# A change to a kernel

A Trainium2 kernel in raw Bass. Each change is traced through the code before it is run; then its result is given, and at the end why.

## The inputs

From the reference program:

~~~python
kernel_name = 'mk_seq_preln_d1_jaxref_r4_e9fa6a'
~~~

The reference program's inputs, by name, type and shape:

~~~text
L0_attn_x: float32 [2, 2048, 256]
L0_attn_Wq: float32 [256, 256]
L0_attn_bq: float32 [256]
L0_attn_Wk: float32 [256, 256]
L0_attn_bk: float32 [256]
L0_attn_Wv: float32 [256, 256]
L0_attn_bv: float32 [256]
L0_attn_Wo: float32 [256, 256]
L0_attn_bo: float32 [256]
L0_ffn_rW1: float32 [256, 512]
L0_ffn_rb1: float32 [512]
L0_ffn_rW2: float32 [512, 4]
L0_ffn_rb2: float32 [4]
L0_ffn_We1: float32 [4, 256, 1024]
L0_ffn_be1: float32 [4, 1024]
L0_ffn_We2: float32 [4, 1024, 256]
L0_ffn_be2: float32 [4, 256]
~~~

## The kernel

This version passes the check below. Parts that the changes do not touch are left out, as marked.

~~~python
from contextlib import ExitStack
import numpy as np
import concourse.bass as bass
from concourse import mybir
F32 = mybir.dt.float32
F32R = mybir.dt.float32r
BF16 = mybir.dt.bfloat16
ALU = mybir.AluOpType
ACT = mybir.ActivationFunctionType
AXIS = mybir.AxisListType
I32 = mybir.dt.int32
U32 = mybir.dt.uint32
P = 128
BATCH, SEQ, DIM = 2, 2048, 256
HEADS = 16
HD = DIM // HEADS
TOKENS = BATCH * SEQ
TILES = TOKENS // P
BT = 4
BLOCK = BT * P
BLOCKS = TOKENS // BLOCK
BPS = SEQ // BLOCK
ST = SEQ // P
KD = DIM // P
NHEADS = BATCH * HEADS
EXPERTS, HIDDEN, RHID = 4, 1024, 512
MH = HIDDEN // P
MR = RHID // P
# ... lines 29 to 32 left out
STACK = HD * len(Q_ROWS)
SROWS = STACK + PIECES
ROW_TILES = 2
ROW_TILE = P // ROW_TILES
SPLIT = SEQ // ROW_TILES
# ... lines 38 to 44 left out
PER_TOKEN = 2
SLOTS = 512
ST_TILES = SLOTS // P
MOE_TILES = PER_TOKEN * TOKENS // SLOTS + EXPERTS - 1
REGION = TOKENS
XS_ROWS = EXPERTS * REGION + SLOTS
GATE_AT, ID_AT, ROW = DIM, DIM + EXPERTS, DIM + 8
# ... lines 52 to 57 stand in the diff
    with engine.Fori(0, pairs - 1) as i:
        body(i, False)
    body(pairs - 1, True)
def wait_apart(engine, count, sem, value, held, held_value):
# ... lines 62 to 67 left out
def load_stack(sp, dram, which, rows, stack, n, split, signal):
    for h in range(ROW_TILES):
        toks = slice(h * SPLIT, (h + 1) * SPLIT) if split else slice(0, SEQ)
# ... lines 71 to 81 left out
    def sb(name, shape, dt=F32):
        return ctx.enter_context(nc.sbuf_tensor(name, shape, dt))
    def sem(name):
        return ctx.enter_context(nc.semaphore(name))
    x_sb, v_sb, ident, max_q, max_k = (keep[n] for n in ("x", "v", "ident", "max_q0", "max_k0"))
# ... lines 87 to 96 left out
    psum = ctx.enter_context(nc.psum_tensor("psum_project", [P, 8, BLOCK], F32))
# ... lines 98 to 100 left out
    ident_in, weights_in, biases_in, pool_set = sem("ident_in"), sem("weights_in"), sem("biases_in"), sem("pool_set")
# ... lines 102 to 113 left out
    block = ctx.enter_context(nc.Block())
# ... lines 115 to 152 left out
    def _(pool):
        nc.gpsimd.memset(half[:], -0.5).then_inc(pool_set, 1)
        nc.gpsimd.memset(v_sb[:, :, 0, :], 0.0).then_inc(pool_set, 1)
        nc.gpsimd.memset(v_sb[:, :, ST + 1, :], 0.0).then_inc(pool_set, 1)
        pool.wait_ge(pool_set, 3)
        with pool.Fori(0, pairs) as i:
            for u in range(2):
                pool.wait_ge(var_ready, 2 * i + u + 1)
                nc.gpsimd.tensor_tensor(rstd[u][:], var[u][:], half[:], ALU.pow).then_inc(rstd_ready, 1)
    @block.vector
    def _(dve):
        count = dve.alloc_register("project_count")
# ... lines 165 to 228 left out
        def transposes(n, u):
            pe.wait_ge(xn_ready, n + 1)
            if not (isinstance(n, int) and n == 0):
                pe.wait_ge(xnT_ready, n)
            for k in range(KD):
                for t in range(BT):
                    last = nc.tensor.transpose(ps_t[:, k, t * P:(t + 1) * P],
                                               xn[u][:, t, k * P:(k + 1) * P], ident[:])
            last.then_inc(t_ready, 1)
# ... lines 238 to 257 left out
def attend(nc, ctx, dram, keep):
    def sb(name, shape, dt=F32):
        return ctx.enter_context(nc.sbuf_tensor(name, shape, dt))
    def sem(name):
        return ctx.enter_context(nc.semaphore(name))
    x_sb, v_sb, o_sb, ident = (keep[n] for n in ("x", "v", "o", "ident"))
# ... lines 264 to 282 left out
    psum = ctx.enter_context(nc.psum_tensor("psum_attend", [P, 8, BLOCK], F32))
# ... lines 284 to 289 left out
    CHUNKS = (0, 2, 1, 3)
# ... lines 291 to 293 left out
    def unit(n, kb, c, ends=False):
        after = (kb > HEADS_AT + 1) + (kb > SHIFT_AT + 1 and not ends)
# ... lines 296 to 305 left out
    PARTS = 2
# ... lines 307 to 310 left out
    w_stored, pads_in = keep["w_stored"], keep["pads_in"]
# ... lines 312 to 337 left out
    block = ctx.enter_context(nc.Block())
# ... lines 339 to 396 left out
        def stage(n, u):
            nc.gpsimd.tensor_copy(v_ones[u][:, :, 0:HD], v_sb[:, ds(n, 1), 1:ST + 1, :].squeeze(1)
                                  ).then_inc(v_in, 1)
        def add_bias(b):
            for vb in range(VB):
                pool.wait_ge(v_copied, VB * b + vb + 1)
                nc.gpsimd.tensor_tensor(v_tiles(b, vb), v_tiles(b, vb),
                                        bias_v[:].rearrange("p (o h d) -> p o h d", o=1, d=HD)
                                        .broadcast_to([P, 2, HEADS, HD]), ALU.add).then_inc(v_biased, 1)
# ... lines 406 to 558 left out
    def _(pe):
        count = pe.alloc_register("attend_count")
# ... lines 561 to 627 left out
        def body(i, last):
            for u in range(2):
# ... lines 630 to 632 left out
                for kb in range(ST):
# ... lines 634 to 661 left out
                    if kb == SHIFT_AT and not ends:
                        wait_bank(shift_unit(n))
                        wait_apart(pe, count, shift_ready, n + 2, ones_set, POOL_SET)
                        transpose_shift(bank_of(shift_unit(n))[0:PIECES * ST, 0:P]).then_inc(s_ready, 1)
# ... lines 666 to 672 stand in the diff
        return ctx.enter_context(nc.semaphore(name))
    x_sb, v_sb, o_sb, ident, jump = (keep[n] for n in ("x", "v", "o", "ident", "jump"))
    w_o, w_r1_hi, w_r1_lo, w_r2, b_r1 = (keep[n] for n in ("w_o", "w_r1_hi", "w_r1_lo", "w_r2", "b_r1"))
    chosen, table = keep["chosen"], keep["table"]
# ... lines 677 to 679 left out
    o_st = sb("o_st", [P, BT, DIM])
    v_st = sb("v_st", [P, BT, DIM])
    v_halo = sb("v_halo", [P, DIM])
    attnT = sb("attnT", [P, KD, BLOCK])
# ... lines 684 to 688 left out
    xT_hi, xT_lo = (sb(n, [P, KD, BLOCK], F32R) for n in ("route_xT_hi", "route_xT_lo"))
# ... lines 690 to 692 left out
    before = sb("before", [P, 2, EXPERTS, EXPERTS])
# ... lines 694 to 697 left out
    regions, full_tiles, tile_at, expert_at, tile_slots = (numbers[:, int(a):int(b)] for a, b in zip(cuts, cuts[1:]))
# ... lines 699 to 712 left out
    count = sb("count", [P, EXPERTS])
    over = sb("over", [P, EXPERTS, STEPS])
    tiles_of = sb("tiles_of", [P, EXPERTS])
    earlier = sb("earlier", [P, EXPERTS, EXPERTS])
    first_tile = sb("first_tile", [P, EXPERTS])
    reached = sb("reached", [P, MOE_TILES, EXPERTS + 1])
    shift_of = sb("shift_of", [P, EXPERTS])
    by_expert = sb("by_expert", [P, MOE_TILES, EXPERTS])
    start_of = sb("start_of", [P, MOE_TILES])
    expert_of = sb("expert_of", [P, MOE_TILES])
    psum = ctx.enter_context(nc.psum_tensor("psum_route", [P, 8, BLOCK], F32))
# ... lines 724 to 731 left out
    a_ready = [sem(f"a_ready{m}") for m in range(KD)]
    a_copied = [sem(f"a_copied{m}") for m in range(KD)]
    o_ready, residual = sem("o_ready"), sem("residual")
    stat_step, var_ready, rstd_ready = sem("stat_step"), sem("route_var"), sem("route_rstd")
    xn_ready, t_ready, hi_ready, lo_ready = (sem(n) for n in ("route_xn", "route_t", "hi_ready", "lo_ready"))
    r_ready = [sem(f"r_ready{m}") for m in range(MR)]
    rh_ready = [sem(f"rh_ready{m}") for m in range(MR)]
# ... lines 739 to 748 stand in the diff
            return dram[name].rearrange(pattern, o=1).partition_broadcast(P)
        def load_band(i):
            if i > 0:
                sp.wait_ge(a_ready[KD - 1], i)
            sp.dma_start(band[:], dram["band"][i % BPS]).then_inc(band_in, 16)
# ... lines 754 to 760 stand in the diff
                         (numbers[:], all_partitions("numbers", "(o n) -> o n")),
                         (ids[:], dram["ids"]), (counting[:], dram["counting"])):
            sp.dma_start(dst, src).then_inc(consts_in, 16)
        for i in range(1, BLOCKS):
# ... lines 765 to 773 stand in the diff
        for u in range(XROWS):
            nc.gpsimd.memset(xrow[u][:, :, ID_AT:ROW], 0.0).then_inc(half_set, 1)
        pool.wait_ge(half_set, SETS)
        def invert(i):
            pool.wait_ge(var_ready, i + 1)
            nc.gpsimd.tensor_tensor(rstd[:], var[:], half[:], ALU.pow).then_inc(rstd_ready, 1)
        def scatter(i):
            if i == 0:
                pool.wait_ge(keep["pads_in"], 16 * (NHEADS + 1))
            pool.wait_ge(slot_ready, i + 1)
            for c in range(PER_TOKEN):
                for t in range(BT):
                    at = slot_at[i % 2][:, c * BT + t:c * BT + t + 1]
                    nc.gpsimd.indirect_dma_start(dram["xs"], bass.IndirectOffsetOnAxis(ap=at, axis=0),
                                                 xrow[i % XROWS][:, t, :], None).then_inc(scattered[i % 2], 16)
        invert(0)
        for i in range(BLOCKS):
            if i + 1 < BLOCKS:
# ... lines 792 to 799 stand in the diff
            heads, kt = (i // BPS) * HEADS, (i % BPS) * BT
            if i > 0:
                act.wait_ge(a_ready[KD - 1], i)
            def tiles(src, at, n):
# ... lines 804 to 821 left out
        def exponentials(i):
            act.wait_ge(shifted, i + 1)
            nc.scalar.activation(prob[:], below_top[:], ACT.Exp).then_inc(exp_ready, 1)
        for i in range(3):
            stage(i)
# ... lines 827 to 833 stand in the diff
                                     ).then_inc(rh_ready[m], 1)
            if i + 1 < BLOCKS:
                copy_hi(i + 1)
            act.wait_ge(lg_ready, i + 1)
            nc.scalar.activation(logitsT[:], ps_r[0], ACT.Copy).then_inc(lg_copied, 1)
            if i >= 1:
                exponentials(i - 1)
# ... lines 841 to 854 stand in the diff
        def small(instruction):
            instruction.then_inc(gate_step, 1)
            done[0] += 1
            dve.wait_ge(gate_step, done[0])
        def read_logits(i):
# ... lines 860 to 866 stand in the diff
            nc.vector.tensor_tensor(below_top[:], logits[:], top[:].unsqueeze(2).broadcast_to(per_token), ALU.subtract
# ... lines 868 to 880 left out
        def weigh(i):
            dve.wait_ge(exp_ready, i + 1)
            small(nc.vector.tensor_reduce(top[:], prob[:], axis=AXIS.X, op=ALU.add))
            small(nc.vector.reciprocal(top[:], top[:]))
            small(nc.vector.tensor_tensor(prob[:], prob[:], top[:].unsqueeze(2).broadcast_to(per_token), ALU.mult))
            small(nc.vector.tensor_tensor(xrow[i % XROWS][:, :, GATE_AT:GATE_AT + EXPERTS], prob[:], mask[:],
                                          ALU.mult))
        def give_slots(i):
# ... lines 889 to 892 left out
            nc.vector.tensor_tensor(free_slot[:], ps_total, before_block, ALU.add).then_inc(place_read, 1)
            dve.wait_ge(place_read, i + 1)
            small(nc.vector.tensor_tensor(picked[:], pick[:], place[:].unsqueeze(1).broadcast_to(per_pick), ALU.mult))
            small(nc.vector.tensor_reduce(slot[:], picked[:], axis=AXIS.X, op=ALU.add))
# ... lines 897 to 927 stand in the diff
            dve.wait_ge(o_ready, i + 1)
            nc.vector.tensor_tensor(x_sb[:, tiles, :].rearrange("p t f -> p (t f)"),
                                    ps_w.rearrange("p b f -> p (b f)"),
                                    x_sb[:, tiles, :].rearrange("p t f -> p (t f)"), ALU.add).then_inc(residual, 1)
# ... lines 932 to 943 left out
            if i >= XROWS:
                dve.wait_ge(scattered[i % 2], 16 * SCATTERS * (i // 2 - 1))
            nc.vector.tensor_copy(row[:, :, ID_AT], ids[:, tiles])
            dve.wait_ge(rstd_ready, i + 1)
            for t in range(BT):
# ... lines 949 to 954 stand in the diff
            nc.vector.tensor_tensor(xT_lo[:], ps_t, xT_hi[:].bitcast(F32), ALU.subtract).then_inc(lo_ready, 1)
            if i >= 2:
                give_slots(i - 2)
            if i + 1 < BLOCKS:
# ... lines 959 to 973 stand in the diff
            pe.wait_ge(band_in, 16 * (i + 1))
            pe.wait_ge(staged, i + 1)
            if i >= 4:
                pe.wait_ge(place_read, i - 3)
# ... lines 978 to 1004 left out
        def transposes(i):
            pe.wait_ge(xn_ready, i + 1)
            if i > 0:
                pe.wait_ge(lo_ready, i)
            for k in range(KD):
                for t in range(BT):
                    last = nc.tensor.transpose(ps_t[:, k, t * P:(t + 1) * P],
                                               xrow[i % XROWS][:, t, k * P:(k + 1) * P], ident[:])
            last.then_inc(t_ready, 1)
# ... lines 1014 to 1041 left out
        def count_slots(i):
# ... lines 1043 to 1051 left out
            for t in range(BT):
# ... lines 1053 to 1058 stand in the diff
        for i in range(BLOCKS):
# ... lines 1060 to 1064 left out
            if i + 1 < BLOCKS:
                projection(i + 1)
            if i >= 1:
# ... lines 1068 to 1312 stand in the diff
            return whole.enter_context(nc.sbuf_tensor(name, shape, dt))
        def sem(name):
            return whole.enter_context(nc.semaphore(name))
# ... lines 1316 to 1323 stand in the diff
        dram["xs"] = nc.dram_tensor("xs", (XS_ROWS, ROW), F32, kind="Internal").ap()
        with ExitStack() as tokens:
            def token_sb(name, shape, dt=F32):
                return tokens.enter_context(nc.sbuf_tensor(name, shape, dt))
# ... lines 1328 to 1332 left out
            with ExitStack() as heads:
                def head_sb(name, shape, dt=F32):
                    return heads.enter_context(nc.sbuf_tensor(name, shape, dt))
# ... lines 1336 to 1340 left out
                keep["bias_v"] = head_sb("bias_v", [P, DIM])
                keep["xnT"] = keep["o"][:, 1:NHEADS + 1].rearrange("p (b k h) t d -> p b k (h t d)", b=BLOCKS, k=KD)
                for stage in (project, attend):
# ... lines 1344 to 1354 stand in the diff
    k = np.where(np.abs(d) <= WINDOW, np.exp(-d ** 2 / np.float32(2.0 * LOCAL_STRENGTH ** 2)), np.float32(0))
    k = k / (k.sum(-1, keepdims=True, dtype=np.float32) + np.float32(EPS))
    k = (np.float32(1.0 - JUMP) * k).astype(np.float32)
# ... lines 1358 to 1370 left out
def kernel(**inputs):
# ... lines 1372 to 1382 left out
    be = np.zeros((EXPERTS, P, MH + DIM), np.float32)
# ... lines 1384 to 1405 left out
    dram = {n: nc.dram_tensor(f"in_{n}", v.shape, mybir.dt.from_np(v.dtype), kind="ExternalInput").ap()
            for n, v in arrays.items()}
    dram["out"] = nc.dram_tensor("out", (TOKENS, DIM), F32, kind="ExternalOutput").ap()
# ... lines 1409 to 1411 left out
~~~

## The check

Each version is built for the chip and then run in the instruction-level simulator with its race detector on. The run must end, and the outputs must be finite and agree with the reference within bounds. A version can fail by a data race, a semaphore race, a deadlock, NaN or inf, wrong values, a read of memory that it has not written, or a refusal by the build. The simulator fills memory that was never written with NaN and refuses most reads of bytes that still belong to an earlier tile. The race detector takes semaphore waits and drains, with what follows from them, as order. Queue order serves between TensorE's matmuls and transposes, except in the row-tile case below; on another engine it does not order a compute instruction's write after an earlier compute instruction's read, whatever the distance. It also counts as data races, when nothing orders them, two engines on one PSUM bank and 32-partition quadrant, reads included; two matmuls from different row tiles of one tiling mode into one bank and quadrant; and two Pool instructions in which different Q7 cores both read or both write the same 16 partitions, the cores being counted from each operand's start partition. A wait on an engine's compute instruction covers its earlier compute instructions. Most reads of SBUF or PSUM bytes last written under another tensor's name are refused, padding included.

## Change 1, to the kernel above

~~~diff
--- before.py
+++ after.py
@@ -52,6 +52,8 @@
 CHUNK = 512
 W_CHUNKS = 2 * DIM * HIDDEN // (P * CHUNK)
 STEPS = TOKENS // SLOTS - 1
+EARLY = PER_TOKEN * SEQ // SLOTS - EXPERTS + 1
+LATE = MOE_TILES - EARLY
 def ds(start, size):
     return bass.ds(start, size)
 def twice(engine, pairs, body):
@@ -666,7 +668,7 @@
         twice(pe, pairs, body)
         pe.wait_ge(o_copied, NHEADS + 1)
         transpose_heads(ps_tr).then_inc(last_tr, 1)
-def route(nc, ctx, dram, keep, block):
+def route_and_experts(nc, ctx, dram, keep, block):
     def sb(name, shape, dt=F32):
         return ctx.enter_context(nc.sbuf_tensor(name, shape, dt))
     def sem(name):
@@ -739,10 +741,48 @@
     lg_ready, lg_copied, lg_tr, lg_read = (sem(n) for n in ("lg_ready", "lg_copied", "lg_tr", "lg_read"))
     gate_step, shifted, exp_ready, mask_ready = (sem(n) for n in ("gate_step", "shifted", "exp_ready", "mask_ready"))
     place_ready, place_read, slot_ready = sem("place_ready"), sem("place_read"), sem("slot_ready")
-    scattered, residual_out, first_weights, table_ready = (
-        keep[n] for n in ("scattered", "residual_out", "first_weights", "table_ready"))
     CONSTS, SETS = 5, 1 + XROWS
     SCATTERS = PER_TOKEN * BT
+    HALF = BLOCKS // BATCH
+    scattered = [sem(f"scattered{u}") for u in range(2)]
+    residual_out = [sem(f"residual_out{h}") for h in range(BATCH)]
+    table_ready = sem("table_ready")
+    LAG, PS_H, H, HALVES = 2, 2, 2, 4
+    TURN = 4
+    w = keep["w"]
+    x_at = x_sb[:].rearrange("p t f -> p (t f)")
+    ends = np.cumsum([0, BT * ROW, BT * ROW, SLOTS, SLOTS, MH + DIM, MH + DIM])
+    xs0, xs1, h0, h1, biases0, biases1 = (x_at[:, int(a):int(b)] for a, b in zip(ends, ends[1:]))
+    xs = [part.rearrange("p (t f) -> p t f", f=ROW) for part in (xs0, xs1)]
+    h, biases = [h0, h1], [biases0, biases1]
+    y = [x_sb[:, HALF * BT:HALF * BT + BT, :], attnT[:].rearrange("p k (a f) -> p (k a) f", f=DIM)]
+    rows = [o_st, v_st]
+    h_hi = [sb(f"h_hi{c}", [P, SLOTS], F32R)[:] for c in range(HALVES)]
+    h_lo = [sb(f"h_lo{c}", [P, SLOTS], F32R)[:] for c in range(HALVES)]
+    xT_hi0 = keep["w_end"][:, 0:KD * SLOTS].rearrange("p (k n) -> p k n", k=KD)
+    xT = [(xT_hi0, sb("xT_lo0", [P, KD, SLOTS], F32R)[:]), (xT_hi[:], xT_lo[:])]
+    gates = [sb(f"gates{u}", [P, BT, EXPERTS]) for u in range(2)]
+    gate = [sb(f"gate{u}", [P, BT]) for u in range(2)]
+    token = [sb(f"token{u}", [P, BT], U32) for u in range(2)]
+    full = sb("full", [P, EXPERTS])
+    first_full = sb("first_full", [P, EXPERTS])
+    taken = sb("taken", [P, EXPERTS])
+    ps_x = psum[:, 2:4, :]
+    ps_h = [psum[:, 4 + c, :] for c in range(PS_H)]
+    ps_y = [psum[:, 6:8, :], psum[:, 0:2, :]]
+    xs_in = [sem(f"xs_in{u}") for u in range(2)]
+    biases_in = [sem(f"biases_in{u}") for u in range(2)]
+    w1_in = [sem(f"w1_in{u}") for u in range(2)]
+    w2_in = [sem(f"w2_in{u}") for u in range(2)]
+    x_tr, x_hi, x_lo = sem("x_tr"), sem("x_hi"), sem("x_lo")
+    prepared, prep_step = sem("prepared"), sem("prep_step")
+    h_ready, gelu_done, h_hi_ready, h_lo_ready, h_used = (
+        sem(n) for n in ("h_ready", "gelu_done", "h_hi_ready", "h_lo_ready", "h_used"))
+    y_read, y_gated, y_summed = (sem(n) for n in ("y_read", "y_gated", "y_summed"))
+    gathered, out_stored = sem("gathered"), sem("out_stored")
+    W1 = W_CHUNKS // 2
+    ROUNDS = HALF // 2
+    LAST_LOGITS, LAST_GATES, LAST_SLOTS, LATE_TABLE = 0, 1, 3, 4
     @block.sync
     def _(sp):
         def all_partitions(name, pattern):
@@ -754,7 +794,7 @@
         def store_residual(i):
             sp.wait_ge(residual, i + 1)
             sp.dma_start(dram["out"].rearrange("(n p) f -> p n f", p=P)[:, i * BT:(i + 1) * BT, :],
-                         x_sb[:, i * BT:(i + 1) * BT, :]).then_inc(residual_out, 16)
+                         x_sb[:, i * BT:(i + 1) * BT, :]).then_inc(residual_out[i // HALF], 16)
         load_band(0)
         for dst, src in ((b_r2[:], all_partitions("rb2", "(o e) -> o e")),
                          (before[:], all_partitions("before", "(o c) e j -> o c e j")),
@@ -765,9 +805,42 @@
             load_band(i)
             store_residual(i - 1)
         sp.wait_ge(staged, BLOCKS)
-        sp.dma_start(keep["w"][0][:].bitcast(F32), dram["w_split"][0:W_CHUNKS].rearrange("c p s f -> p c s f")
-                     ).then_inc(first_weights, 16)
+        def load_tile(i):
+            u = i % 2
+            if i == 0:
+                sp.wait_ge(residual_out[0], 16 * HALF)
+                sp.wait_ge(table_ready, 1)
+                for parity in range(2):
+                    sp.wait_ge(scattered[parity], 16 * SCATTERS * ROUNDS)
+            elif i == EARLY:
+                sp.wait_ge(table_ready, 2)
+                for parity in range(2):
+                    sp.wait_ge(scattered[parity], 16 * SCATTERS * BLOCKS // 2)
+            start = sp.value_load(table[0:1, 0, i:i + 1], min_val=0, max_val=EXPERTS * REGION)
+            expert = sp.value_load(table[0:1, 1, i:i + 1], min_val=0, max_val=EXPERTS - 1)
+            if i >= 2:
+                sp.wait_ge(x_tr, i - 1)
+                sp.wait_ge(prepared, i - 1)
+            sp.dma_start(xs[u], dram["xs"][ds(start, SLOTS), :].rearrange("(t p) f -> p t f", p=P)
+                         ).then_inc(xs_in[u], 16)
+            if i >= 2:
+                sp.wait_ge(h_ready, MH * (i - 1))
+            sp.dma_start(w[u][:, 0:W1].bitcast(F32),
+                         dram["w_split"][ds(expert * W_CHUNKS, W1)].rearrange("c p s f -> p c s f")
+                         ).then_inc(w1_in[u], 16)
+            if i >= 2:
+                sp.wait_ge(h_used, MH * (i - 1))
+            sp.dma_start(w[u][:, W1:].bitcast(F32),
+                         dram["w_split"][ds(expert * W_CHUNKS + W1, W_CHUNKS - W1)].rearrange("c p s f -> p c s f")
+                         ).then_inc(w2_in[u], 16)
+            if i >= 2:
+                sp.wait_ge(gelu_done, MH * (i - 1))
+                sp.wait_ge(y_read, i - 1)
+            sp.dma_start(biases[u], dram["be"][ds(expert, 1)].squeeze(0)).then_inc(biases_in[u], 16)
+        load_tile(0)
         store_residual(BLOCKS - 1)
+        for i in range(1, MOE_TILES):
+            load_tile(i)
     @block.gpsimd
     def _(pool):
         nc.gpsimd.memset(half[:], -0.5).then_inc(half_set, 1)
@@ -792,8 +865,36 @@
                 invert(i + 1)
             if i >= 2:
                 scatter(i - 2)
-        for i in range(BLOCKS - 2, BLOCKS):
-            scatter(i)
+        scatter(BLOCKS - 2)
+        def gather_rows(i):
+            u = i % 2
+            pool.wait_ge(prepared, i + 1)
+            if i == 0:
+                pool.wait_ge(residual_out[0], 16 * HALF)
+                pool.wait_ge(a_ready[KD - 1], BLOCKS)
+            else:
+                pool.wait_ge(out_stored, 16 * BT * i)
+            if i == EARLY:
+                pool.wait_ge(residual_out[1], 16 * HALF)
+            for t in range(BT):
+                nc.gpsimd.indirect_dma_start(rows[u][:, t, :], None, dram["out"],
+                                             bass.IndirectOffsetOnAxis(ap=token[u][:, t:t + 1], axis=0),
+                                             bounds_check=TOKENS - 1, oob_is_err=False).then_inc(gathered, 16)
+        def store_rows(i):
+            u = i % 2
+            pool.wait_ge(y_summed, i + 1)
+            for t in range(BT):
+                nc.gpsimd.indirect_dma_start(dram["out"],
+                                             bass.IndirectOffsetOnAxis(ap=token[u][:, t:t + 1], axis=0),
+                                             y[u][:, t, :], None,
+                                             bounds_check=TOKENS - 1, oob_is_err=False).then_inc(out_stored, 16)
+        gather_rows(0)
+        scatter(BLOCKS - 1)
+        store_rows(0)
+        for i in range(1, MOE_TILES):
+            gather_rows(i)
+            store_rows(i)
+        pool.wait_ge(out_stored, 16 * BT * MOE_TILES)
     @block.scalar
     def _(act):
         def stage(i):
@@ -827,7 +928,16 @@
             copy_heads(i)
             if i == 1:
                 copy_hi(0)
+        def split_x(i):
+            act.wait_ge(x_tr, i + 1)
+            if i == 1:
+                act.wait_ge(r_ready[MR - 1], BLOCKS)
+            if i >= 2:
+                act.wait_ge(h_ready, MH * (i - 1))
+            nc.scalar.activation(xT[i % 2][0], ps_x, ACT.Copy).then_inc(x_hi, 1)
         for i in range(BLOCKS):
+            if i == BLOCKS - 1:
+                split_x(0)
             for m in range(MR):
                 act.wait_ge(r_ready[m], i + 1)
                 nc.scalar.activation(rh[:, m, :], ps_r[m % 2], ACT.Gelu, bias=b_r1[:, m:m + 1]
@@ -841,14 +951,29 @@
             if i + 3 < BLOCKS:
                 stage(i + 3)
                 copy_heads(i + 3)
-        exponentials(BLOCKS - 1)
+        def gelu(i, m):
+            s = MH * i + m
+            act.wait_ge(h_ready, s + 1)
+            if s < H:
+                act.wait_ge(residual_out[0], 16 * HALF)
+            else:
+                act.wait_ge(h_lo_ready, s - H + 1)
+            nc.scalar.activation(h[m % H], ps_h[m % PS_H], ACT.Gelu, bias=biases[i % 2][:, m:m + 1]
+                                 ).then_inc(gelu_done, 1)
+        for i in range(MOE_TILES):
+            act.wait_ge(biases_in[i % 2], 16 * (i // 2 + 1))
+            for m in range(MH):
+                if m == TURN + LAG and i + 1 < MOE_TILES:
+                    split_x(i + 1)
+                gelu(i, m)
+                if i == 0 and m == LAST_GATES:
+                    exponentials(BLOCKS - 1)
     @block.vector
     def _(dve):
         done = [0]
         per_token = [P, BT, EXPERTS]
         versus = [P, BT, EXPERTS, EXPERTS]
         per_pick = [P, PER_TOKEN, BT, EXPERTS]
-        per_tile = [P, MOE_TILES, EXPERTS]
         pairwise = [P, EXPERTS, EXPERTS]
         dve.wait_ge(half_set, SETS)
         dve.wait_ge(consts_in, 16 * CONSTS)
@@ -860,7 +985,7 @@
             dve.wait_ge(lg_tr, i + 1)
             nc.vector.tensor_reduce(logits[:], ps_r[1].rearrange("p (c j e) -> p c e j", c=BT, j=MR)[:, :, 0:EXPERTS, :],
                                     axis=AXIS.X, op=ALU.add).then_inc(lg_read, 1)
-        def gate(i):
+        def choose(i):
             dve.wait_ge(lg_read, i + 1)
             small(nc.vector.tensor_tensor(logits[:], logits[:], b_r2[:].unsqueeze(1).broadcast_to(per_token), ALU.add))
             small(nc.vector.tensor_reduce(top[:], logits[:], axis=AXIS.X, op=ALU.max))
@@ -897,31 +1022,48 @@
             if i >= 2:
                 dve.wait_ge(scattered[i % 2], 16 * SCATTERS * (i // 2))
             nc.vector.tensor_copy(slot_at[i % 2][:], slot[:].rearrange("p c t -> p (c t)")).then_inc(slot_ready, 1)
-        def tabulate():
+        def list_tiles(first_of, first, n, taken_of):
+            per_tile = [P, n, EXPERTS]
+            upto, pick_of, by = reached[:, 0:n], chosen[:, first:first + n], by_expert[:, 0:n]
+            starts, experts_of = start_of[:, 0:n], expert_of[:, 0:n]
+            small(nc.vector.memset(upto, 0.0))
+            small(nc.vector.tensor_tensor(upto[:, :, 0:EXPERTS], tile_at[:, 0:n].unsqueeze(2).broadcast_to(per_tile),
+                                          first_of.unsqueeze(1).broadcast_to(per_tile), ALU.is_ge))
+            small(nc.vector.tensor_tensor(pick_of, upto[:, :, 0:EXPERTS], upto[:, :, 1:EXPERTS + 1], ALU.subtract))
+            if taken_of is None:
+                small(nc.vector.scalar_tensor_tensor(shift_of[:], first_of, -float(SLOTS), regions, ALU.mult, ALU.add))
+            else:
+                small(nc.vector.tensor_tensor(shift_of[:], taken_of, first_of, ALU.subtract))
+                small(nc.vector.scalar_tensor_tensor(shift_of[:], shift_of[:], float(SLOTS), regions, ALU.mult, ALU.add))
+            small(nc.vector.tensor_tensor(by, pick_of, shift_of[:].unsqueeze(1).broadcast_to(per_tile), ALU.mult))
+            small(nc.vector.tensor_reduce(starts, by, axis=AXIS.X, op=ALU.add))
+            small(nc.vector.tensor_tensor(starts, starts, tile_slots[:, 0:n], ALU.add))
+            small(nc.vector.tensor_scalar_min(starts, starts, float(EXPERTS * REGION)))
+            small(nc.vector.tensor_copy(table[:, 0, first:first + n], starts))
+            small(nc.vector.tensor_tensor(by, pick_of, expert_at.unsqueeze(1).broadcast_to(per_tile), ALU.mult))
+            small(nc.vector.tensor_reduce(experts_of, by, axis=AXIS.X, op=ALU.add))
+            nc.vector.tensor_copy(table[:, 1, first:first + n], experts_of).then_inc(table_ready, 1)
+        def sum_earlier(out, tiles):
+            small(nc.vector.tensor_tensor(earlier[:], before[:, 1], tiles.unsqueeze(1).broadcast_to(pairwise), ALU.mult))
+            small(nc.vector.tensor_reduce(out, earlier[:], axis=AXIS.X, op=ALU.add))
+        def count_tiles(out, op):
+            per_step = [P, EXPERTS, STEPS]
             small(nc.vector.tensor_tensor(count[:], free_slot[:], regions, ALU.subtract))
-            small(nc.vector.tensor_tensor(over[:], count[:].unsqueeze(2).broadcast_to([P, EXPERTS, STEPS]),
-                                          full_tiles.unsqueeze(1).broadcast_to([P, EXPERTS, STEPS]), ALU.is_gt))
-            small(nc.vector.tensor_reduce(tiles_of[:], over[:], axis=AXIS.X, op=ALU.add))
-            small(nc.vector.tensor_scalar_add(tiles_of[:], tiles_of[:], 1.0))
-            small(nc.vector.tensor_tensor(earlier[:], before[:, 1], tiles_of[:].unsqueeze(1).broadcast_to(pairwise),
-                                          ALU.mult))
-            small(nc.vector.tensor_reduce(first_tile[:], earlier[:], axis=AXIS.X, op=ALU.add))
-            small(nc.vector.memset(reached[:], 0.0))
-            small(nc.vector.tensor_tensor(reached[:, :, 0:EXPERTS], tile_at.unsqueeze(2).broadcast_to(per_tile),
-                                          first_tile[:].unsqueeze(1).broadcast_to(per_tile), ALU.is_ge))
-            small(nc.vector.tensor_tensor(chosen[:], reached[:, :, 0:EXPERTS], reached[:, :, 1:EXPERTS + 1],
-                                          ALU.subtract))
-            small(nc.vector.scalar_tensor_tensor(shift_of[:], first_tile[:], -float(SLOTS), regions, ALU.mult, ALU.add))
-            small(nc.vector.tensor_tensor(by_expert[:], chosen[:], shift_of[:].unsqueeze(1).broadcast_to(per_tile),
-                                          ALU.mult))
-            small(nc.vector.tensor_reduce(start_of[:], by_expert[:], axis=AXIS.X, op=ALU.add))
-            small(nc.vector.tensor_tensor(start_of[:], start_of[:], tile_slots, ALU.add))
-            small(nc.vector.tensor_scalar_min(start_of[:], start_of[:], float(EXPERTS * REGION)))
-            small(nc.vector.tensor_copy(table[:, 0, :], start_of[:]))
-            small(nc.vector.tensor_tensor(by_expert[:], chosen[:], expert_at.unsqueeze(1).broadcast_to(per_tile),
-                                          ALU.mult))
-            small(nc.vector.tensor_reduce(expert_of[:], by_expert[:], axis=AXIS.X, op=ALU.add))
-            nc.vector.tensor_copy(table[:, 1, :], expert_of[:]).then_inc(table_ready, 1)
+            small(nc.vector.tensor_tensor(over[:], count[:].unsqueeze(2).broadcast_to(per_step),
+                                          full_tiles.unsqueeze(1).broadcast_to(per_step), op))
+            small(nc.vector.tensor_reduce(out, over[:], axis=AXIS.X, op=ALU.add))
+        def list_early():
+            count_tiles(full[:], ALU.is_ge)
+            sum_earlier(first_full[:], full[:])
+            list_tiles(first_full[:], 0, EARLY, None)
+            small(nc.vector.tensor_scalar(taken[:], first_full[:], -1.0, float(EARLY), ALU.mult, ALU.add))
+            small(nc.vector.tensor_scalar_max(taken[:], taken[:], 0.0))
+            small(nc.vector.tensor_tensor(taken[:], taken[:], full[:], ALU.min))
+        def list_late():
+            count_tiles(tiles_of[:], ALU.is_gt)
+            small(nc.vector.scalar_tensor_tensor(tiles_of[:], tiles_of[:], 1.0, taken[:], ALU.add, ALU.subtract))
+            sum_earlier(first_tile[:], tiles_of[:])
+            list_tiles(first_tile[:], EARLY, LATE, taken[:])
         def normalise(i):
             tiles = slice(i * BT, (i + 1) * BT)
             row = xrow[i % XROWS]
@@ -949,6 +1091,51 @@
                 last = nc.vector.tensor_scalar(row[:, t, 0:DIM], x_sb[:, i * BT + t, :],
                                                mv[:, t, 0:1], rstd[:, t:t + 1], ALU.subtract, ALU.mult)
             last.then_inc(xn_ready, 1)
+        def split_x(i):
+            dve.wait_ge(x_hi, i + 1)
+            hi, lo = xT[i % 2]
+            nc.vector.tensor_tensor(lo, ps_x, hi.bitcast(F32), ALU.subtract).then_inc(x_lo, 1)
+        def prepare(i):
+            u = i % 2
+            dve.wait_ge(xs_in[u], 16 * (i // 2 + 1))
+            nc.vector.tensor_tensor(gates[u][:], xs[u][:, :, GATE_AT:GATE_AT + EXPERTS],
+                                    chosen[:, i].unsqueeze(1).broadcast_to([P, BT, EXPERTS]), ALU.mult
+                                    ).then_inc(prep_step, 1)
+            if i >= 2:
+                dve.wait_ge(out_stored, 16 * BT * (i - 1))
+            dve.wait_ge(prep_step, 2 * i + 1)
+            nc.vector.tensor_reduce(gate[u][:], gates[u][:], axis=AXIS.X, op=ALU.add).then_inc(prep_step, 1)
+            nc.vector.tensor_copy(token[u][:], xs[u][:, :, ID_AT]).then_inc(prepared, 1)
+        def halves(i, m):
+            s = MH * i + m
+            if s >= HALVES:
+                dve.wait_ge(h_used, s - HALVES + 1)
+            dve.wait_ge(gelu_done, s + 1)
+            nc.vector.tensor_copy(h_hi[m % HALVES], h[m % H]).then_inc(h_hi_ready, 1)
+            dve.wait_ge(h_hi_ready, s + 1)
+            nc.vector.tensor_tensor(h_lo[m % HALVES], h[m % H], h_hi[m % HALVES].bitcast(F32),
+                                    ALU.subtract).then_inc(h_lo_ready, 1)
+        def add_bias(i):
+            u = i % 2
+            dve.wait_ge(h_used, MH * (i + 1))
+            if i == 0:
+                dve.wait_ge(residual_out[1], 16 * HALF)
+            elif i >= 2:
+                dve.wait_ge(out_stored, 16 * BT * (i - 1))
+            nc.vector.tensor_tensor(y[u], ps_y[u].rearrange("p b (t f) -> p (b t) f", f=DIM),
+                                    biases[u][:, MH:].unsqueeze(1).broadcast_to([P, BT, DIM]), ALU.add
+                                    ).then_inc(y_read, 1)
+        def weigh_rows(i):
+            u = i % 2
+            dve.wait_ge(y_read, i + 1)
+            dve.wait_ge(prep_step, 2 * i + 2)
+            nc.vector.tensor_tensor(y[u], y[u], gate[u][:].unsqueeze(2).broadcast_to([P, BT, DIM]), ALU.mult
+                                    ).then_inc(y_gated, 1)
+        def accumulate(i):
+            u = i % 2
+            dve.wait_ge(y_gated, i + 1)
+            dve.wait_ge(gathered, 16 * BT * (i + 1))
+            nc.vector.tensor_tensor(y[u], y[u], rows[u][:], ALU.add).then_inc(y_summed, 1)
         normalise(0)
         for i in range(BLOCKS):
             dve.wait_ge(hi_ready, i + 1)
@@ -959,15 +1146,40 @@
                 normalise(i + 1)
             else:
                 read_logits(i - 1)
+                split_x(0)
+                prepare(0)
             if i >= 1:
-                gate(i - 1)
+                choose(i - 1)
                 weigh(i - 1)
+            if i == HALF + 1:
+                list_early()
         give_slots(BLOCKS - 2)
-        read_logits(BLOCKS - 1)
-        gate(BLOCKS - 1)
-        weigh(BLOCKS - 1)
-        give_slots(BLOCKS - 1)
-        tabulate()
+        for i in range(MOE_TILES):
+            for m in range(MH):
+                if m == TURN + LAG and i + 1 < MOE_TILES:
+                    split_x(i + 1)
+                halves(i, m)
+                if i >= 1:
+                    if m == 1:
+                        add_bias(i - 1)
+                    elif m == 2:
+                        weigh_rows(i - 1)
+                    elif m == 3:
+                        accumulate(i - 1)
+                elif m == LAST_LOGITS:
+                    read_logits(BLOCKS - 1)
+                elif m == LAST_GATES:
+                    choose(BLOCKS - 1)
+                elif m == LAST_SLOTS:
+                    give_slots(BLOCKS - 1)
+                    weigh(BLOCKS - 1)
+                elif m == LATE_TABLE:
+                    list_late()
+                if m == TURN + LAG and i + 1 < MOE_TILES:
+                    prepare(i + 1)
+        add_bias(MOE_TILES - 1)
+        weigh_rows(MOE_TILES - 1)
+        accumulate(MOE_TILES - 1)
     @block.tensor
     def _(pe):
         def heads(i):
@@ -1053,6 +1265,51 @@
                 last = nc.tensor.matmul(ps_total, counting[:, 1, :], cells[:, t * EXPERTS:(t + 1) * EXPERTS],
                                         start=False, stop=t == BT - 1)
             last.then_inc(place_ready, 1)
+        def tile_transposes(i):
+            u = i % 2
+            pe.wait_ge(xs_in[u], 16 * (i // 2 + 1))
+            if i == 0:
+                pe.wait_ge(residual, BLOCKS)
+            else:
+                pe.wait_ge(x_lo, i)
+            for k in range(KD):
+                for t in range(BT):
+                    last = nc.tensor.transpose(ps_x[:, k, t * P:(t + 1) * P], xs[u][:, t, k * P:(k + 1) * P], ident[:])
+            last.then_inc(x_tr, 1)
+        def hidden(i, m):
+            u, s = i % 2, MH * i + m
+            if m == 0:
+                pe.wait_ge(x_lo, i + 1)
+                pe.wait_ge(w1_in[u], 16 * (i // 2 + 1))
+            if s >= PS_H:
+                pe.wait_ge(gelu_done, s - PS_H + 1)
+            hi, lo = xT[u]
+            at = (m % 4) * P
+            terms = [(c, xx, k) for c, xx in ((0, hi), (0, lo), (1, hi)) for k in range(KD)]
+            for j, (c, xx, k) in enumerate(terms):
+                last = nc.tensor.matmul(ps_h[m % PS_H], w[u][:, 2 * k + m // 4, c, at:at + P], xx[:, k, :],
+                                        start=j == 0, stop=j == len(terms) - 1)
+            last.then_inc(h_ready, 1)
+        def output(i, m):
+            u, s = i % 2, MH * i + m
+            if m == 0:
+                pe.wait_ge(w2_in[u], 16 * (i // 2 + 1))
+                if i == 0:
+                    pe.wait_ge(lg_read, BLOCKS)
+                elif i == 1:
+                    pe.wait_ge(place_read, BLOCKS)
+                else:
+                    pe.wait_ge(y_read, i - 1)
+            pe.wait_ge(h_lo_ready, s + 1)
+            chunk, at = W1 + m // 2, (m % 2) * DIM
+            for t in range(BT):
+                toks = slice(t * P, (t + 1) * P)
+                for j, (hs, c) in enumerate(((h_hi, 0), (h_hi, 1), (h_lo, 0))):
+                    last = nc.tensor.matmul(ps_y[u][:, t // 2, (t % 2) * DIM:(t % 2 + 1) * DIM],
+                                            hs[m % HALVES][:, toks], w[u][:, chunk, c, at:at + DIM],
+                                            start=m == 0 and j == 0 and t % 2 == 0,
+                                            stop=m == MH - 1 and j == 2 and t % 2 == 1)
+            last.then_inc(h_used, 1)
         heads(0)
         projection(0)
         heads(1)
@@ -1068,245 +1325,25 @@
                 transpose_logits(i - 1)
             if i + 2 < BLOCKS:
                 heads(i + 2)
+            if i == BLOCKS - 1:
+                tile_transposes(0)
             router(i)
         count_slots(BLOCKS - 2)
+        hidden(0, 0)
         router_logits(BLOCKS - 1)
+        hidden(0, 1)
         transpose_logits(BLOCKS - 1)
-        count_slots(BLOCKS - 1)
-def experts(nc, ctx, dram, keep, block):
-    def sb(name, shape, dt=F32):
-        return ctx.enter_context(nc.sbuf_tensor(name, shape, dt))
-    def sem(name):
-        return ctx.enter_context(nc.semaphore(name))
-    LAG, PS_H, H, HALVES = 2, 2, 2, 4
-    TURN = 4
-    ident, w, chosen, table = (keep[n] for n in ("ident", "w", "chosen", "table"))
-    xs = [sb(f"xs{u}", [P, BT, ROW]) for u in range(2)]
-    biases = [sb(f"biases{u}", [P, MH + DIM]) for u in range(2)]
-    xT = [(sb(f"xT_hi{u}", [P, KD, SLOTS], F32R), sb(f"xT_lo{u}", [P, KD, SLOTS], F32R)) for u in range(2)]
-    h = [sb(f"h{c}", [P, SLOTS]) for c in range(H)]
-    h_hi = [sb(f"h_hi{c}", [P, SLOTS], F32R) for c in range(HALVES)]
-    h_lo = [sb(f"h_lo{c}", [P, SLOTS], F32R) for c in range(HALVES)]
-    gates = [sb(f"gates{u}", [P, BT, EXPERTS]) for u in range(2)]
-    gate = [sb(f"gate{u}", [P, BT]) for u in range(2)]
-    token = [sb(f"token{u}", [P, BT], U32) for u in range(2)]
-    rows = [sb(f"rows{u}", [P, BT, DIM]) for u in range(2)]
-    y = [sb(f"y{u}", [P, BT, DIM]) for u in range(2)]
-    psum = ctx.enter_context(nc.psum_tensor("psum_experts", [P, 8, BLOCK], F32))
-    ps_h = [psum[:, c, :] for c in range(PS_H)]
-    ps_x = psum[:, 2:4, :]
-    ps_y = [psum[:, 4 + 2 * u:6 + 2 * u, :] for u in range(2)]
-    scattered, residual_out, first_weights, table_ready = (
-        keep[n] for n in ("scattered", "residual_out", "first_weights", "table_ready"))
-    xs_in = [sem(f"xs_in{u}") for u in range(2)]
-    biases_in = [sem(f"biases_in{u}") for u in range(2)]
-    w1_in = [sem(f"w1_in{u}") for u in range(2)]
-    w2_in = [sem(f"w2_in{u}") for u in range(2)]
-    x_tr, x_hi, x_lo = sem("x_tr"), sem("x_hi"), sem("x_lo")
-    prepared, prep_step = sem("prepared"), sem("prep_step")
-    h_ready, gelu_done, hi_ready, lo_ready, h_used = (
-        sem(n) for n in ("h_ready", "gelu_done", "h_hi_ready", "h_lo_ready", "h_used"))
-    y_read, y_gated, y_summed = (sem(n) for n in ("y_read", "y_gated", "y_summed"))
-    rows_set, gathered, out_stored = sem("rows_set"), sem("gathered"), sem("out_stored")
-    W1 = W_CHUNKS // 2
-    SCATTERS = PER_TOKEN * BT * BLOCKS // 2
-    @block.sync
-    def _(sp):
-        for u in range(2):
-            sp.wait_ge(scattered[u], 16 * SCATTERS)
-        for i in range(MOE_TILES):
-            u = i % 2
-            if i == 0:
-                start, expert = 0, 0
-            else:
-                sp.wait_ge(table_ready, 1)
-                start = sp.value_load(table[0:1, 0, i:i + 1], min_val=0, max_val=EXPERTS * REGION)
-                expert = sp.value_load(table[0:1, 1, i:i + 1], min_val=0, max_val=EXPERTS - 1)
-            if i >= 2:
-                sp.wait_ge(x_tr, i - 1)
-                sp.wait_ge(prepared, i - 1)
-            sp.dma_start(xs[u][:], dram["xs"][ds(start, SLOTS), :].rearrange("(t p) f -> p t f", p=P)
-                         ).then_inc(xs_in[u], 16)
-            if i >= 1:
-                if i >= 2:
-                    sp.wait_ge(h_ready, MH * (i - 1))
-                sp.dma_start(w[u][:, 0:W1].bitcast(F32),
-                             dram["w_split"][ds(expert * W_CHUNKS, W1)].rearrange("c p s f -> p c s f")
-                             ).then_inc(w1_in[u], 16)
-                if i >= 2:
-                    sp.wait_ge(h_used, MH * (i - 1))
-                sp.dma_start(w[u][:, W1:].bitcast(F32),
-                             dram["w_split"][ds(expert * W_CHUNKS + W1, W_CHUNKS - W1)].rearrange("c p s f -> p c s f")
-                             ).then_inc(w2_in[u], 16)
-            if i >= 2:
-                sp.wait_ge(gelu_done, MH * (i - 1))
-                sp.wait_ge(y_read, i - 1)
-            sp.dma_start(biases[u][:], dram["be"][ds(expert, 1)].squeeze(0)).then_inc(biases_in[u], 16)
-    @block.gpsimd
-    def _(pool):
-        pool.wait_ge(table_ready, 1)
-        for u in range(2):
-            pool.wait_ge(scattered[u], 16 * SCATTERS)
-        for u in range(2):
-            nc.gpsimd.memset(rows[u][:], 0.0).then_inc(rows_set, 1)
-        pool.wait_ge(rows_set, 2)
-        pool.wait_ge(residual_out, 16 * BLOCKS)
-        for i in range(MOE_TILES):
-            u = i % 2
-            pool.wait_ge(prepared, i + 1)
-            if i >= 1:
-                pool.wait_ge(out_stored, 16 * BT * i)
-            for t in range(BT):
-                nc.gpsimd.indirect_dma_start(rows[u][:, t, :], None, dram["out"],
-                                             bass.IndirectOffsetOnAxis(ap=token[u][:, t:t + 1], axis=0),
-                                             bounds_check=TOKENS - 1, oob_is_err=False).then_inc(gathered, 16)
-            pool.wait_ge(y_summed, i + 1)
-            for t in range(BT):
-                nc.gpsimd.indirect_dma_start(dram["out"],
-                                             bass.IndirectOffsetOnAxis(ap=token[u][:, t:t + 1], axis=0),
-                                             y[u][:, t, :], None,
-                                             bounds_check=TOKENS - 1, oob_is_err=False).then_inc(out_stored, 16)
-        pool.wait_ge(out_stored, 16 * BT * MOE_TILES)
-    @block.scalar
-    def _(act):
-        def split_x(i):
-            act.wait_ge(x_tr, i + 1)
-            if i >= 2:
-                act.wait_ge(h_ready, MH * (i - 1))
-            nc.scalar.activation(xT[i % 2][0][:], ps_x, ACT.Copy).then_inc(x_hi, 1)
-        split_x(0)
-        for i in range(MOE_TILES):
-            act.wait_ge(biases_in[i % 2], 16 * (i // 2 + 1))
-            for m in range(MH):
-                s = MH * i + m
-                if m == TURN + LAG and i + 1 < MOE_TILES:
-                    split_x(i + 1)
-                act.wait_ge(h_ready, s + 1)
-                if s >= H:
-                    act.wait_ge(lo_ready, s - H + 1)
-                nc.scalar.activation(h[m % H][:], ps_h[m % PS_H], ACT.Gelu, bias=biases[i % 2][:, m:m + 1]
-                                     ).then_inc(gelu_done, 1)
-    @block.vector
-    def _(dve):
-        def split_x(i):
-            dve.wait_ge(x_hi, i + 1)
-            hi, lo = xT[i % 2]
-            nc.vector.tensor_tensor(lo[:], ps_x, hi[:].bitcast(F32), ALU.subtract).then_inc(x_lo, 1)
-        def prepare(i):
-            u = i % 2
-            dve.wait_ge(xs_in[u], 16 * (i // 2 + 1))
-            nc.vector.tensor_tensor(gates[u][:], xs[u][:, :, GATE_AT:GATE_AT + EXPERTS],
-                                    chosen[:, i].unsqueeze(1).broadcast_to([P, BT, EXPERTS]), ALU.mult
-                                    ).then_inc(prep_step, 1)
-            if i >= 2:
-                dve.wait_ge(out_stored, 16 * BT * (i - 1))
-            dve.wait_ge(prep_step, 2 * i + 1)
-            nc.vector.tensor_reduce(gate[u][:], gates[u][:], axis=AXIS.X, op=ALU.add).then_inc(prep_step, 1)
-            nc.vector.tensor_copy(token[u][:], xs[u][:, :, ID_AT]).then_inc(prepared, 1)
-        def halves(i, m):
-            s = MH * i + m
-            if s >= HALVES:
-                dve.wait_ge(h_used, s - HALVES + 1)
-            dve.wait_ge(gelu_done, s + 1)
-            nc.vector.tensor_copy(h_hi[m % HALVES][:], h[m % H][:]).then_inc(hi_ready, 1)
-            dve.wait_ge(hi_ready, s + 1)
-            nc.vector.tensor_tensor(h_lo[m % HALVES][:], h[m % H][:], h_hi[m % HALVES][:].bitcast(F32),
-                                    ALU.subtract).then_inc(lo_ready, 1)
-        def add_bias(i):
-            u = i % 2
-            dve.wait_ge(h_used, MH * (i + 1))
-            if i >= 2:
-                dve.wait_ge(out_stored, 16 * BT * (i - 1))
-            nc.vector.tensor_tensor(y[u][:], ps_y[u].rearrange("p b (t f) -> p (b t) f", f=DIM),
-                                    biases[u][:, MH:].unsqueeze(1).broadcast_to([P, BT, DIM]), ALU.add
-                                    ).then_inc(y_read, 1)
-        def weigh(i):
-            u = i % 2
-            dve.wait_ge(y_read, i + 1)
-            dve.wait_ge(prep_step, 2 * i + 2)
-            nc.vector.tensor_tensor(y[u][:], y[u][:], gate[u][:].unsqueeze(2).broadcast_to([P, BT, DIM]), ALU.mult
-                                    ).then_inc(y_gated, 1)
-        def accumulate(i):
-            u = i % 2
-            dve.wait_ge(y_gated, i + 1)
-            dve.wait_ge(gathered, 16 * BT * (i + 1))
-            nc.vector.tensor_tensor(y[u][:], y[u][:], rows[u][:], ALU.add).then_inc(y_summed, 1)
-        split_x(0)
-        prepare(0)
-        for i in range(MOE_TILES):
-            for m in range(MH):
-                if m == TURN + LAG and i + 1 < MOE_TILES:
-                    split_x(i + 1)
-                halves(i, m)
-                if i >= 1:
-                    if m == 1:
-                        add_bias(i - 1)
-                    elif m == 2:
-                        weigh(i - 1)
-                    elif m == 3:
-                        accumulate(i - 1)
-                if m == TURN + LAG and i + 1 < MOE_TILES:
-                    prepare(i + 1)
-        add_bias(MOE_TILES - 1)
-        weigh(MOE_TILES - 1)
-        accumulate(MOE_TILES - 1)
-    @block.tensor
-    def _(pe):
-        def transposes(i):
-            u = i % 2
-            pe.wait_ge(xs_in[u], 16 * (i // 2 + 1))
-            if i >= 1:
-                pe.wait_ge(x_lo, i)
-            for k in range(KD):
-                for t in range(BT):
-                    last = nc.tensor.transpose(ps_x[:, k, t * P:(t + 1) * P], xs[u][:, t, k * P:(k + 1) * P], ident[:])
-            last.then_inc(x_tr, 1)
-        def hidden(i, m):
-            u, s = i % 2, MH * i + m
-            if m == 0:
-                pe.wait_ge(x_lo, i + 1)
-                if i == 0:
-                    pe.wait_ge(first_weights, 16)
-                else:
-                    pe.wait_ge(w1_in[u], 16 * ((i + 1) // 2))
-            if s >= PS_H:
-                pe.wait_ge(gelu_done, s - PS_H + 1)
-            hi, lo = xT[u]
-            at = (m % 4) * P
-            terms = [(c, xx, k) for c, xx in ((0, hi), (0, lo), (1, hi)) for k in range(KD)]
-            for j, (c, xx, k) in enumerate(terms):
-                last = nc.tensor.matmul(ps_h[m % PS_H], w[u][:, 2 * k + m // 4, c, at:at + P], xx[:, k, :],
-                                        start=j == 0, stop=j == len(terms) - 1)
-            last.then_inc(h_ready, 1)
-        def output(i, m):
-            u, s = i % 2, MH * i + m
-            if m == 0:
-                if i >= 1:
-                    pe.wait_ge(w2_in[u], 16 * ((i + 1) // 2))
-                if i >= 2:
-                    pe.wait_ge(y_read, i - 1)
-            pe.wait_ge(lo_ready, s + 1)
-            chunk, at = W1 + m // 2, (m % 2) * DIM
-            for t in range(BT):
-                toks = slice(t * P, (t + 1) * P)
-                for j, (hs, c) in enumerate(((h_hi, 0), (h_hi, 1), (h_lo, 0))):
-                    last = nc.tensor.matmul(ps_y[u][:, t // 2, (t % 2) * DIM:(t % 2 + 1) * DIM],
-                                            hs[m % HALVES][:, toks], w[u][:, chunk, c, at:at + DIM],
-                                            start=m == 0 and j == 0 and t % 2 == 0,
-                                            stop=m == MH - 1 and j == 2 and t % 2 == 1)
-            last.then_inc(h_used, 1)
-        transposes(0)
-        for m in range(LAG):
-            hidden(0, m)
         for i in range(MOE_TILES):
             for m in range(MH):
                 if m == TURN and i + 1 < MOE_TILES:
-                    transposes(i + 1)
+                    tile_transposes(i + 1)
                 if m + LAG < MH:
                     hidden(i, m + LAG)
                 elif i + 1 < MOE_TILES:
                     hidden(i + 1, m + LAG - MH)
                 output(i, m)
+                if i == 0 and m == LAST_GATES:
+                    count_slots(BLOCKS - 1)
 def program(nc, dram):
     with ExitStack() as whole:
         def sb(name, shape, dt=F32):
@@ -1316,8 +1353,7 @@
         keep = {
             "x": sb("x_sb", [P, TILES, DIM]), "ident": sb("ident_sb", [P, P]), "jump": sb("jump_sb", [P, P]),
             "chosen": sb("chosen", [P, MOE_TILES, EXPERTS]), "table": sb("table", [P, 2, MOE_TILES], I32),
-            "w_stored": sem("w_stored"), "pads_in": sem("pads_in"), "scattered": [sem(f"scattered{u}") for u in range(2)],
-            "residual_out": sem("residual_out"), "first_weights": sem("first_weights"), "table_ready": sem("table_ready"),
+            "w_stored": sem("w_stored"), "pads_in": sem("pads_in"),
         }
         dram["qk_pieces"] = nc.dram_tensor("qk_pieces", (2, NHEADS, HD, PIECES, SEQ), F32, kind="Internal").ap()
         dram["w_split"] = nc.dram_tensor("w_split", (EXPERTS * W_CHUNKS, P, 2, CHUNK), F32, kind="Internal").ap()
@@ -1344,11 +1380,9 @@
                     with ExitStack() as ctx:
                         stage(nc, ctx, dram, keep)
             keep["w"] = [token_sb(f"w{u}", [P, W_CHUNKS, 2, CHUNK], F32R) for u in range(2)]
-            token_sb("o_end", [P, NHEADS * (ST + 2) * HD + (NHEADS + 1) * ST * HD - 4 * W_CHUNKS * CHUNK])
-            with nc.Block() as block:
-                for stage in (route, experts):
-                    with ExitStack() as ctx:
-                        stage(nc, ctx, dram, keep, block)
+            keep["w_end"] = token_sb("w_end", [P, NHEADS * (ST + 2) * HD + (NHEADS + 1) * ST * HD - 4 * W_CHUNKS * CHUNK], F32R)
+            with nc.Block() as block, ExitStack() as ctx:
+                route_and_experts(nc, ctx, dram, keep, block)
 def local_band():
     q, t = np.arange(SEQ)[:, None], np.arange(SEQ)[None, :]
     d = (q - t).astype(np.float32)
~~~

### Trace

1. The hunks in order.
 - Constants: EARLY = 2*2048/512 - 4 + 1 = 5; MOE_TILES = 2*4096/512 + 3 = 19; LATE = 14.
 - `route` becomes `route_and_experts`, with one psum tensor `psum_route`. `scattered`, `residual_out[2]` and `table_ready` become local semaphores.
 - Aliases: xs, h and biases lie in `x_sb`; y in `x_sb` tiles 16..19 and in `attnT`; rows in `o_st` and `v_st`; xT_hi0 in `w_end`; xT[1] in the router's xT_hi/xT_lo; ps_x on banks 2-3, ps_h on 4-5, ps_y on 6-7 and 0-1.
 - Sync: `load_tile` with a value_load for each tile. Pool: `gather_rows`/`store_rows` around `scatter(7)`. Act: `split_x(0)` ahead of the last router block, then `gelu`. DVE: `list_early`, `list_late` and an interleaved tail. PE: `tile_transposes(0)`, `hidden`, `output`.
 - `program`: `w_end` becomes F32R and both stages share one ExitStack.

2. Aliasing in `x_sb`. ROW = 264, BT*ROW = 1056, SLOTS = 512, MH+DIM = 264. The ends are 0, 1056, 2112, 2624, 3136, 3400, 3664. The first half of `x_sb` is 16 tiles * 256 = 4096 elements, so everything fits in tiles 0..14. y[0] is tiles 16..19, which is block 4. Shapes agree: `x_sb[:, 16:20, :]` is [P,4,256]; attnT is [P,2,512], and `(a f)` with f=256 gives [P,4,256].

3. Do the loads into xs0, xs1 and biases come after every reader of `x_sb` blocks 0..3? `load_tile(0)` waits `residual_out[0] >= 16*HALF` = 64, covering four stores. DVE readers of blocks 0..3 are the residual add and `normalise(i)`, whose last is normalise(3). `load_tile(0)` also waits `table_ready >= 1`, raised by `list_early` at i == HALF+1 = 5 on DVE. That comes after normalise(6), and a wait on a compute instruction covers the engine's earlier compute instructions. Closed by `sp.wait_ge(table_ready, 1)`.

4. The DVE loop and the list. At i=5 the order is give_slots(3) (`if i >= 2`), normalise(6), choose(4), weigh(4), list_early. `free_slot` after give_slots(3) holds the counts of blocks 0..3, which is half the tokens. `count_tiles(full, is_ge)` compares `free_slot` - regions with `full_tiles`. The earlier code used is_gt with `full_tiles`, then added 1 to get the ceiling, so `full_tiles` is 512, 1024, ... with STEPS = 7. is_ge therefore gives floor(count/512) for counts up to 2048, at most 4. Total picks are 2*2048 = 4096 = 8 tiles; floors over four experts sum to at least 8-3 = 5, since fractions sum to an integer at most 3. So EARLY = 5 is always available.

5. Are the early rows scattered and complete? Load 0 waits `scattered[parity] >= 16*SCATTERS*ROUNDS` = 16*8*2 = 256 on each parity. Blocks 0, 2 fill parity 0 and 1, 3 parity 1. Could scatters of block 4 meet that count in place of block 2? That would let one wait be met by different increments. Scatter(4) on pool waits slot_ready >= 5, and give_slots(4) waits `scattered[i % 2] >= 16*SCATTERS*(i//2)` = 256 before its slot copy. So scatter(4) starts only after 256 has been reached. Closed by that line in `give_slots`. The late wait, 16*8*8//2 = 512 per parity, is the final total.

6. Rows of `xs` read early against scatters still writing. Tile i reads `dram["xs"]` at start + 512 rows within full early slots. Scatters 4..7 write other slots of the same regions, at dynamic addresses. Does the detector see indirect writes as the whole `xs` tensor? Loads 1..3 have no order with scatter(6) and scatter(7) in general. The passing code has scatters of blocks in flight together on `xs` with no mutual order, so indirect writes to one tensor are at least not counted against each other there. If the simulator takes actual addresses, the rows are disjoint: early tiles cover slots below 512*taken, and later tokens take higher slots. The printed lines do not decide the granularity; it remains a risk.

7. The same question for `out`. `gather_rows(0)` reads `out` rows of tokens from blocks 0..3 after `residual_out[0] >= 64`. store_residual(4..7) write rows 2048 and up. store_rows(0..4) write rows below 2048. At i == EARLY the gather waits `residual_out[1] >= 64`. Actual rows are disjoint. Within the early tiles every row is a real token, since tiles are full, so no padding id reaches the other half. Duplicates: one token appears in two tiles, and gather i waits `out_stored >= 64*i`, so they are ordered.

8. Late tiles. `taken` = min(max(5 - first_full, 0), full): for full (2,2,2,2), first_full = 0,2,4,6, taken = 2,2,1,0, sum 5. `scalar_tensor_tensor(tiles_of, tiles_of, 1.0, taken, add, subtract)` gives floor((count-1)/512)+1-taken. An expert with count 0 gives 1. Total ≤ 19 - 5 = 14 = LATE, as the sum of max(1, ceil) is at most 16+3 and taken removes 5. Could the remainder be zero or negative? With count = 512*taken exactly, it is 0. Then first_tile of expert e equals that of e+1, and `upto[e]-upto[e+1]` is 0 everywhere: that expert is never picked. Good.
 Start: early, regions - first*512 + tile_slots[i]; late, (taken - first)*512 + regions + tile_slots[j], with j from 0 in both lists. `reached[:, 0:n]` uses `tile_at[:, 0:n]` from 0. Expert 3 has `upto[:, :, EXPERTS]` zero, so surplus late tiles belong to expert 3 past its end, clamped to 16384. That is the former behaviour; the pads' filling is left out.

9. `table` and `chosen` by parts. `list_late` writes table[:, :, 5:] while SP reads i < 5: disjoint. SP reads i >= 5 after table_ready 2. DVE's `small` waits on gate_step order all but the last copy; `table_ready` ends the list. In `list_late`, `experts_of` is rewritten: the previous reader, the last table copy of list_early, carries table_ready and not gate_step. The next `small` after it is on the same engine and its wait covers earlier instructions. Closed by `dve.wait_ge(gate_step, done[0])`.
 prepare(i) reads chosen: prepare(5) sits at i=4, m=6, far after list_late at i=0, m=4. prepare(0) reads chosen[:,0] by list_early. Fine.

10. DVE i=7 tail: read_logits(6), split_x(0), prepare(0), choose(6), weigh(6), then give_slots(6). split_x(0) waits x_hi 1, which needs Act split_x(0) at i=7 before its gelu router loop; that waits x_tr 1 from PE's tile_transposes(0), which waits xs_in[0] and `residual >= 8`. residual 8 is raised in normalise(7), at DVE i=6. xs_in needs load_tile(0), needing residual_out[0], table_ready 1 and scattered 256 each: scatter(3) runs on pool at i=5, needing slot_ready 4, given at DVE i=5. SP first runs load_band up to 7, waiting a_ready, and store_residual up to 6, then staged 8. No cycle.

11. Bank use. ps_x on banks 2-3: what else uses them? The layout lines 724 to 731 are left out. residual >= 8 before tile_transposes(0) suggests ps_w is at 2-3, read by the residual add; ps_w is released there. ps_r users wait `r_ready` and `lg_read`; `output(0,0)` waits lg_read 8 for banks 6-7, so ps_r is 6-7. `output(1,0)` waits place_read 8 for banks 0-1, so place/total and possibly the attention banks are there. ps_h on 4-5 is then ps_t: hidden(0,0) waits x_lo 1, whose DVE instruction follows lo_ready 8 in program order, so ps_t's readers are covered on DVE; Act's hi read is covered since lo waits hi_ready. Is the attention heads' bank read finished too? heads(7) copies precede in the chain a_copied → o_ready → residual. Consistent.

12. Is `count_slots(7)` on bank 0-1 deadlock-free? PE order: i=0 m=0, m=1, then count_slots(7), which waits mask_ready 8 from choose(7). DVE at m=1 runs halves(0,1), then choose(7). choose(7) waits lg_read 8 from m=0 read_logits(7), which waits lg_tr 8 by transpose_logits(7), which PE issues before its loop. That needs lg_copied 8 by Act, in its i=7 router loop before gelu. Before it PE's hidden(0,0) needs x_lo 1 and w1_in[0], on SP in load_tile(0). PE output(0,0) waits lg_read 8 and h_lo_ready 1, both at DVE m=0. Output(0,1) waits h_lo_ready 2. Good.
 DVE m=3: halves(0,3) needs gelu(0,3); hidden(0,3) is issued at PE m=1 before count_slots. Act at m=1 runs exponentials(7), waiting shifted 8 from choose(7) on DVE m=1, which follows halves(0,1). Then give_slots(7) waits place_ready 8, from PE m=1 count_slots(7). weigh(7) waits exp_ready 8. halves(0,2) needs gelu(0,2) after exponentials. No cycle.

13. The pool side: gather_rows(0), scatter(7), store_rows(0). scatter(7) waits slot_ready 8, DVE m=3. give_slots(7) waits `scattered[1] >= 16*8*3`: scatter(5), issued at pool i=7. Now weigh(7) moved after give_slots(7): scatter(7) reads xrow[7 % XROWS], whose gate columns are written by weigh(7), while scatter waits only `slot_ready >= 8`, incremented by give_slots(7)'s last instruction. Who orders weigh(7)'s xrow write before scatter(7)? Earlier blocks are safe: weigh(6) runs at DVE i=7, before give_slots(6). For block 7 the printed order is `give_slots(BLOCKS - 1)` and then `weigh(BLOCKS - 1)`. weigh's last instruction writes `xrow[i % XROWS][:, :, GATE_AT:GATE_AT + EXPERTS]`, and the scatter sends the full row `xrow[i % XROWS][:, t, :]`, those four columns included.

14. Does some other pool wait cover it? gather_rows(0) waits prepared 1, residual_out[0] and a_ready, all earlier than weigh(7). scatter(7) adds only slot_ready 8. The `gate_step` wait inside weigh holds DVE, not pool. The increment that releases the pool belongs to an instruction issued ahead of weigh's four, so it covers nothing after it. weigh(7) is four dependent small instructions, while the scatter may start at once. The write and the DMA read are unordered on every schedule. If the DMA wins, the gates of block 7 are those left in the buffer by an earlier block.

15. Remaining places, briefly. y[0] at block 4 waits residual_out[1] = 64 in add_bias(0). y[1] in attnT: add_bias(1) writes after place_read and h_used, with the projection long done. `rows` wait a_ready 8 before o_st/v_st are filled. h in `x_sb`: gelu's first two wait residual_out[0], and x_lo reached through h_ready places them after normalise. xT[1] on Act waits r_ready 8, so the router has finished reading it; DVE's lo write follows x_hi. `w_end` is written by split_x(0) before any read under that name.

16. Weighing. The table arithmetic, aliases and wait chain close on the printed lines, with the granularity of `xs` and `out` in the detector undecided. The missing order between weigh(7)'s gate write and scatter(7)'s read exists on every run, and the detector judges order rather than luck. A data race on `xrow` is expected first; wrong gates would be its consequence.

Verdict before the run: it fails with a data race (chance of passing: 5 in 100).

### Result

The version failed with a data race.

~~~text
RaceCondition: Single-core race (core 0)
WRITE(xrow3) without proper synchronization with prior op READ(xrow3) that updates scattered1 to 464, but this WRITE only waited on scattered1 >= 384. The prior op is SDMA packets on SWDGE queue 0 (qPoolDynamic) engines 0,1,2,3,4,5,6,7,8,9,10,11,12,13,14,15 (#64 on engine 0).
Prior Instruction I-6653 :  PL DMACopy out=[dt.float32@xs_set:[[264, 16896], [1, 264]]] in=[dt.float32@xrow3_set:[[1056, 128], [1, 264]], dt.uint32@slot_at1_set+4:[[8, 128], [1, 1]], R[Pool_last_index_6651]] queue=qPoolDynamic mode=Copy oob_is_err=True cce_op=AluOpType.bypass single_packet=False ant_dge_precooked=False  update:S[scattered1]+=16
Current Instruction I-8513 : DVE TensorTensor wait:S[gate_step]>=154 out=[dt.float32@xrow3_set+256:[[1056, 128], [264, 4], [1, 4]]] in=[dt.float32@prob_set:[[16, 128], [1, 16]], dt.float32@mask_set:[[16, 128], [1, 16]]] op=AluOpType.mult  update:S[gate_step]++1
~~~

## Trying a fix

Step 13 found this fault. I-6653 is a scatter(7) read of `xrow3`, raising `scattered1` to 464; I-8513 is the final gate write of weigh(7), columns 256 to 259. The repair must put `weigh(BLOCKS - 1)` ahead of `give_slots(BLOCKS - 1)`, whose `slot_ready` releases the scatter.

~~~diff
--- before.py
+++ after.py
@@ -1172,6 +1172,6 @@
                     choose(BLOCKS - 1)
                 elif m == LAST_SLOTS:
+                    weigh(BLOCKS - 1)
                     give_slots(BLOCKS - 1)
-                    weigh(BLOCKS - 1)
                 elif m == LATE_TABLE:
                     list_late()
~~~

The last write of weigh(7) now precedes the increment that makes `slot_ready` 8, so scatter(7) waits behind it, as for blocks 0 to 6. No deadlock follows: `exp_ready` 8 needs `shifted` 8 from choose(7) at m == 1, and Act issues the exponentials before gelu(0, 2). No count changes. What remains is a race that the first stop hid, in the loads of `xs`, the gathers of `out` or the later tiles. Chance of passing: 84 in 100.

The patched version passed the check.

The run confirms the order for this check; the patched version was not run on a chip. The patch cures the fault and gives up starting `give_slots(7)` before the wait on `exp_ready`. A pool wait in `scatter` for `weigh(7)`'s last increment would be another place to mend (not run), so "must put" in the try is too strong. That `choose(7)` raises `shifted` rests on left-out lines. "What remains is a race" is false as a statement: the run reports none.

## Why change 1 failed

A wait covers only what precedes the increment it counts. Before the change `weigh(BLOCKS - 1)` stood ahead of `give_slots(BLOCKS - 1)`, so the increment covered the gates; the change put it behind.

A run on a chip could go wrong: the Trainium skill's page "Trainium Architecture — The Big Picture" says that the engines run in parallel and synchronize only through semaphores. The rows could carry stale gates, likely block 3's, as both blocks use one buffer (not run).

The trace in hindsight. The trace's verdict was right, and step 13 decided it.

Step 8 is false in "that expert is never picked": this holds for experts 0 to 2. Expert 3 has `upto[:, :, EXPERTS]` zero, so it is picked for surplus tiles even with no rows left, as the same step's later sentence says.

The patched version settles for this checker the doubt of steps 6 and 7 over early accesses to `xs` and `out` beside later writes. Steps 11 and 12 leaned on left-out lines for the bank layout and for the waits of `count_slots`, the logits and `place_ready`.

To carry over. When calls are reordered, check that the waits ahead of each read, a DMA's included, still cover every write to the bytes it reads.
